# A change to a kernel

A Trainium2 kernel in Tile for eight cores. Each change is traced through the code before it is run; then its result is given, and at the end why.

## The inputs

From the reference program:

~~~python
kernel_name = 'mk_audio_tower_d1_tok_audfeat512_r4_936d05'
~~~

The reference program's inputs, by name, type and shape, before any split over the cores:

~~~text
x: bfloat16 [64, 32, 250]
L0_tok_W_ve: bfloat16 [128, 32]
L0_tok_b_ve: bfloat16 [128]
L0_tok_W_lin: bfloat16 [128, 128]
L0_tok_b_lin: bfloat16 [128]
L0_attn_w_qkv: bfloat16 [384, 128]
L0_attn_w_out: bfloat16 [128, 128]
L0_attn_b_out: bfloat16 [128]
L0_ffn_attn_w: bfloat16 [128, 1]
L0_ffn_attn_b: bfloat16 [1]
L0_ffn_gate_w: bfloat16 [128, 8]
L0_ffn_gate_b: bfloat16 [8]
L0_ffn_w1: bfloat16 [8, 128, 512]
L0_ffn_b1: bfloat16 [8, 512]
L0_ffn_w2: bfloat16 [8, 512, 128]
L0_ffn_b2: bfloat16 [8, 128]
~~~

## The kernel

This version passes the check below. Lines that stand in the diff are not repeated here, as marked.

~~~python
import math
from contextlib import ExitStack
import numpy as np
import ml_dtypes
import concourse.bass as bass
import concourse.tile as tile
from concourse import mybir
from concourse.libnrt import (
    PhysicalAddress,
    get_dma_mask_from_physical,
    logical_to_physical_core_id,
)
F32 = mybir.dt.float32
BF = mybir.dt.bfloat16
U32 = mybir.dt.uint32
ACTF = mybir.ActivationFunctionType
ALU = mybir.AluOpType
AX = mybir.AxisListType
T = 250
HT = 125
D = 128
NB = 8
NH = 8
NE = 8
ALPHA = 0.1
DECAY = -math.log(0.9)
EPS = 1e-5
def input_shard_spec():
    return {"x": (("core_a", "core_b", "hbm"), None, None)}
def _smoothing():
    a = np.zeros((T, T))
    a[0, 0] = 1.0
    for t in range(1, T):
        a[t] = (1 - ALPHA) * a[t - 1]
        a[t, t] += ALPHA
    m = 0.5 * (a + a[::-1, ::-1])
    d = np.zeros((T, T))
    for t in range(1, T):
        d[t, t] = 1.0
        d[t, t - 1] = -1.0
    return m @ d
def _consts():
    p = np.arange(128)
    eye = np.eye(128)
    cen = eye - 1.0 / 128
    mdt = _smoothing().T
    md = np.zeros((128, 2, T))
    md[:HT] = mdt.reshape(2, HT, T).transpose(1, 0, 2)
    diag = np.zeros((128, HT))
    k = np.arange(HT)
    diag[:HT] = np.exp(DECAY * np.maximum(k[:, None] - k[None, :], 0))
    q = np.arange(T)
    fq = np.zeros((128, T))
    fk = np.zeros((128, T))
    for j in range(4):
        r = 32 * j + 16
        fq[r] = 1.0
        fk[r] = np.where(q < HT, -q, 0)
        fq[r + 1] = (q >= HT)
# ... lines 60 to 70 stand in the diff
    PE, DVE, ACT, POOL, SP = nc.tensor, nc.vector, nc.scalar, nc.gpsimd, nc.sync
    out = outs[0]
    ca_np, cb_np = _consts()
    ca_d = nc.inline_tensor(ca_np, name="const_a")
    cb_d = nc.inline_tensor(cb_np, name="const_b")
    with ExitStack() as st:
        cp = st.enter_context(tc.sbuf_pool(name="consts", bufs=1))
        wk = st.enter_context(tc.sbuf_pool(name="work", bufs=2))
        ps_sc = st.enter_context(tc.psum_pool(name="ps_sc", bufs=2))
        ps_o = st.enter_context(tc.psum_pool(name="ps_o", bufs=1))
        ps_m = st.enter_context(tc.psum_pool(name="ps_m", bufs=3))
        def mt(shape, dt, name):
            return ps_m.tile(shape, dt, name=name, tag="m")
        nc.scalar.preload_act_table_set("exp_and_others")
        x_sb = cp.tile([128, 2, T], BF, name="x_sb")
        SP.dma_start(out=x_sb[:], in_=ins["x"][:, :, :].rearrange("(g b) c t -> (b c) g t", g=2))
        ca = cp.tile([128, 256 + 2 * T], BF, name="ca")
        ACT.dma_start(out=ca[:], in_=ca_d[:, :])
        ident = ca[:, 0:128]
        cen = ca[:, 128:256]
        mdt = ca[:, 256:].rearrange("p (c t) -> p c t", c=2)
        wlin = cp.tile([128, 128], BF, name="wlin")
        ACT.dma_start(out=wlin[:], in_=ins["L0_tok_W_lin"][:, :])
        wve = cp.tile([128, 32], BF, name="wve")
# ... lines 95 to 106 stand in the diff
            SP.dma_start(out=bcol[:, i:i + 1], in_=ins[nm][:].rearrange("(p o) -> p o", o=1))
        wout = cp.tile([128, 128], BF, name="wout")
        SP.dma_start(out=wout[:], in_=ins["L0_attn_w_out"][:, :])
        aw = cp.tile([128, 1], BF, name="aw")
        SP.dma_start(out=aw[:], in_=ins["L0_ffn_attn_w"][:, :])
        gw_b = cp.tile([128, NE], BF, name="gw_b")
        SP.dma_start(out=gw_b[:], in_=ins["L0_ffn_gate_w"][:, :])
        gb_b = cp.tile([128, NE], BF, name="gb_b")
        SP.dma_start(
            out=gb_b[:],
# ... lines 117 to 142 stand in the diff
        hbufs = []
        for i in range(NH_BUF):
            hb = cp.tile([128, 4, 256], BF, name=f"hbuf{i}")
            POOL.memset(hb[:, :, T:256], 0.0)
# ... lines 147 to 156 stand in the diff
        DVE.tensor_copy(wl[:], wl_ps[:])
        wve4 = cp.tile([128, 4, 32], BF, name="wve4")
        DVE.tensor_copy(wve4[:], wve[:].unsqueeze(1).to_broadcast([128, 4, 32]))
        w2_ps = mt([128, 256], F32, "w2_ps")
# ... lines 161 to 172 stand in the diff
                PE.matmul(
                    xs_ps[:, g, :], lhsT=xT[:, c, g, :], rhs=mdt[0:HT, c, :],
                    start=(g == 0 and c == 0), stop=(c == 1), skip_group_check=True,
# ... lines 176 to 193 stand in the diff
        PE.matmul(bt_ps[:, 1:2], lhsT=wl[:, 0:128], rhs=bcol[:, 0:1], start=False, stop=False, skip_group_check=True)
        PE.matmul(bt_ps[:, 1:2], lhsT=ident, rhs=bcol[:, 1:2], start=False, stop=False, skip_group_check=True)
        PE.matmul(bt_ps[:, 1:2], lhsT=ident, rhs=bcol[:, 2:3], start=False, stop=True, skip_group_check=True)
        btok = cp.tile([128, 2], BF, name="btok")
        DVE.tensor_copy(btok[:], bt_ps[:, 0:2])
        bc_ps = mt([128, 2], F32, "bc_ps")
# ... lines 200 to 221 stand in the diff
                    PE.matmul(
# ... lines 223 to 234 stand in the diff
                    PE.matmul(
                        rb_ps[:, i, c * HT:(c + 1) * HT],
# ... lines 237 to 250 stand in the diff
                b = 2 * p + i
                PE.matmul(
# ... lines 253 to 261 stand in the diff
            for g in range(2):
                PE.matmul(
# ... lines 264 to 270 stand in the diff
            )
            qp = qpads[b % NQ]
            for j in range(4):
                POOL.tensor_copy(qp[32 * j:32 * j + 32, :, j, :], q_sb[32 * j:32 * j + 32, :, :])
            k_ps = mt([128, 2, T], F32, "k_ps")
            for g in range(2):
                PE.matmul(
# ... lines 278 to 325 stand in the diff
            DVE.tensor_tensor(
# ... lines 327 to 335 stand in the diff
            r_ps = mt([128, 2, T], F32, "r_ps")
            for i in range(2):
                b = 2 * p + i
                PE.matmul(r_ps[:, i, :], lhsT=w2p[:, b % 4, 128:256], rhs=xs[:, b // 4, :],
# ... lines 340 to 364 stand in the diff
                    accum_out=pl[:, i:i + 1],
# ... lines 366 to 386 stand in the diff
                    )
                    SP.dma_start(
# ... lines 389 to 423 stand in the diff
            DVE.reciprocal(rden[:], den[:])
            if total is None:
                DVE.scalar_tensor_tensor(out=dst, in0=th[:], scalar=1.0, in1=rden[:], op0=ALU.add, op1=ALU.mult)
            else:
                DVE.scalar_tensor_tensor(out=dst, in0=th[:], scalar=1.0, in1=rden[:], op0=ALU.add, op1=ALU.mult,
                                         accum_out=total)
        def ffn_hidden(b, k):
# ... lines 431 to 443 stand in the diff
                    h_ps[:, :, 0:500].rearrange("p a (j t) -> p a j t", j=2), ACTF.Gelu,
                )
# ... lines 446 to 452 stand in the diff
                for c in range(4):
                    PE.matmul(
# ... lines 455 to 465 stand in the diff
                          start=(j == 0), stop=False, skip_group_check=True)
                PE.matmul(r_ps[:, j, :], lhsT=attnT[b][:, j::2], rhs=wo[:, 0:128],
# ... lines 468 to 481 stand in the diff
        R0 = [sum(RN[:r]) for r in range(len(RN))]
        o_sb = [cp.tile([HT, n, 256], BF, name=f"o_sb{r}") for r, n in enumerate(RN)]
        gath = [cp.tile([HT, 8, n, 256], BF, name=f"gath{r}") for r, n in enumerate(RN)]
        out_v = out[:, :, :].rearrange("(r b) (p j) o -> p r b (j o)", r=8, j=2)
        def round_of(b):
            return max(r for r in range(len(RN)) if R0[r] <= b)
# ... lines 488 to 497 stand in the diff
                        if task[0] <= 0:
                            try:
# ... lines 500 to 539 stand in the diff
            send(tc, cc, r, R0[r], n, o_sb, gath, out_v)
def send(tc, cc, r, b0, n, o_sb, gath, out_v):
    nc = tc.nc
    for arm in tc.SwitchCoreId([mybir.EngineType.Pool, mybir.EngineType.SP], n=256):
        rank = arm.logical % 8
        base = arm.logical - rank
        par = arm.node_id_4 & 1
        phys0 = logical_to_physical_core_id(base, par, trn_type="TRN2")
        if rank == 0:
            total = sum(
                bin(get_dma_mask_from_physical(logical_to_physical_core_id(base + k, par, trn_type="TRN2"), phys0)).count("1")
                for k in range(1, 8)
            )
            nc.sync.dma_start(out=out_v[:, 0, b0:b0 + n, :], in_=o_sb[r][:])
            cc.wait_entry_barrier(synchronizes=[g[:] for g in gath])
            cc.wait_inc(cc.sems[r], total, acquire=[gath[r][:]])
            for i in range(n):
                nc.sync.dma_start(out=out_v[:, 1:8, b0 + i, :], in_=gath[r][:, 1:8, i, :])
        else:
            me = int(arm) % 128
            pa = PhysicalAddress.from_phys(phys0)
            cc.remote_dma(
                gath[r][:, rank], o_sb[r][:], remote_sem=cc.sems[r], pid=pa.pnc, routing_id=pa.rid,
                dma_engine_mask=get_dma_mask_from_physical(me, phys0),
            )
~~~

## The check

Each version is built for the chip and then run in the instruction-level simulator with its race detector on. The run must end, and the outputs must be finite and agree with the reference within bounds. A version can fail by a data race, a semaphore race, a deadlock, NaN or inf, wrong values, a read of memory that it has not written, or a refusal by the build. The simulator fills memory that was never written with NaN and refuses most reads of bytes that still belong to an earlier tile. Tile gives a tile its slot at its first write; tiles of one tag take their slots in the order in which the code first writes them, while other ready work may be reordered; a deadlock over slots is found when the kernel is built. The race detector takes semaphore waits and drains, with what follows from them, as order. Queue order serves between TensorE's matmuls and transposes, except in the row-tile case below; on another engine it does not order a compute instruction's write after an earlier compute instruction's read, whatever the distance. It also counts as data races, when nothing orders them, two engines on one PSUM bank and 32-partition quadrant, reads included; two matmuls from different row tiles of one tiling mode into one bank and quadrant; and two Pool instructions in which different Q7 cores both read or both write the same 16 partitions, the cores being counted from each operand's start partition. A wait on an engine's compute instruction covers its earlier compute instructions. Most reads of SBUF or PSUM bytes last written under another tensor's name are refused, padding included.

## Change 1, to the kernel above

~~~diff
--- before.py
+++ after.py
@@ -60,11 +60,14 @@
         fk[r + 1] = np.where(q >= HT, -q, 0)
         fq[r + 2] = np.where(q < HT, -q, 0)
         fk[r + 2] = (q >= HT)
+        fk[r + 3] = 1.0
     row0 = np.zeros((128, T))
     row0[0] = 1.0
     oc = np.full((128, 2), 1.0 / 128)
+    dadd = np.zeros((128, HT))
+    dadd[:HT] = np.maximum(k[:, None] - k[None, :], 0)
     a = np.concatenate([eye, cen, md.reshape(128, 2 * T)], axis=1)
-    b = np.concatenate([diag, p[:, None], fq, fk, row0, oc], axis=1)
+    b = np.concatenate([diag, p[:, None], fq, fk, row0, oc, dadd], axis=1)
     return a.astype(ml_dtypes.bfloat16), b.astype(ml_dtypes.bfloat16)
 def kernel(tc, ins, outs):
     nc = tc.nc
@@ -95,12 +98,13 @@
         ACT.dma_start(out=wve[:], in_=ins["L0_tok_W_ve"][:, :])
         wqkv = cp.tile([128, 3, 128], BF, name="wqkv")
         SP.dma_start(out=wqkv[:], in_=ins["L0_attn_w_qkv"][:, :].rearrange("(i o) h -> o i h", i=3))
-        cb = cp.tile([128, 126 + 3 * T + 2], BF, name="cb")
+        cb = cp.tile([128, 126 + 3 * T + 2 + HT], BF, name="cb")
         SP.dma_start(out=cb[:], in_=cb_d[:, :])
         ediag = cb[0:HT, 0:HT]
         fq = cb[:, 126:126 + T]
         fk = cb[:, 126 + T:126 + 2 * T]
         row0 = cb[:, 126 + 2 * T:126 + 3 * T]
+        dadd = cb[0:HT, 126 + 3 * T + 2:]
         onec = cb[:, 126 + 3 * T:126 + 3 * T + 1]
         bcol = cp.tile([128, 3], BF, name="bcol")
         for i, nm in enumerate(["L0_tok_b_ve", "L0_tok_b_lin", "L0_attn_b_out"]):
@@ -117,26 +121,28 @@
             in_=ins["L0_ffn_gate_b"][:].rearrange("(o e) -> o e", o=1).to_broadcast([128, NE]),
         )
         w2p = cp.tile([128, 4, 256], BF, name="w2p")
-        DVE.memset(w2p[:], 0.0)
+        POOL.memset(w2p[:], 0.0)
         wq_p = cp.tile([128, 8, 32], BF, name="wq_p")
-        DVE.memset(wq_p[:], 0.0)
+        POOL.memset(wq_p[:], 0.0)
         wk_p = cp.tile([128, 8, 32], BF, name="wk_p")
-        DVE.memset(wk_p[:], 0.0)
+        POOL.memset(wk_p[:], 0.0)
         brow = cp.tile([128, 128], BF, name="brow")
-        DVE.memset(brow[:], 0.0)
+        POOL.memset(brow[:], 0.0)
         NQ = 3
         qpads, vaugs = [], []
         for i in range(NQ):
             qp = cp.tile([128, 2, 4, T], BF, name=f"qpad{i}")
-            DVE.memset(qp[:], 0.0)
+            POOL.memset(qp[:], 0.0)
             qpads.append(qp)
             va = cp.tile([HT, 2, NH, 17], BF, name=f"vaug{i}")
             DVE.memset(va[:], 1.0)
             vaugs.append(va)
+        mhalf = cp.tile([HT, 4], F32, name="mhalf")
+        DVE.memset(mhalf[:], -0.5)
         b1p = cp.tile([128, 512], BF, name="b1p")
-        POOL.memset(b1p[:], 0.0)
+        DVE.memset(b1p[:], 0.0)
         b2p = cp.tile([128, 128], BF, name="b2p")
-        POOL.memset(b2p[:], 0.0)
+        DVE.memset(b2p[:], 0.0)
         POOL.dma_start(out=b1p[0:NE, :], in_=ins["L0_ffn_b1"][:, :])
         POOL.dma_start(out=b2p[0:NE, :], in_=ins["L0_ffn_b2"][:, :])
         NH_BUF = 3
@@ -147,10 +153,12 @@
             hbufs.append(hb)
         w1s = [cp.tile([128, 512], BF, name=f"w1s{i}") for i in range(2 * NB)]
         w2s = [cp.tile([128, 4, 128], BF, name=f"w2s{i}") for i in range(2 * NB)]
-        iota = cp.tile([128, 1], F32, name="iota")
-        DVE.tensor_copy(iota[:], cb[:, 125:126])
-        fqb = cp.tile([128, NB, T], BF, name="fqb")
-        DVE.tensor_copy(fqb[:], fq.unsqueeze(1).to_broadcast([128, NB, T]))
+        xT_ps = mt([HT, 2, 2, 128], BF, "xT_ps")
+        for g in range(2):
+            for c in range(2):
+                PE.transpose(xT_ps[:, c, g, :], x_sb[:, g, c * HT:(c + 1) * HT], ident)
+        xT = cp.tile([HT, 2, 2, 128], BF, name="xT")
+        ACT.copy(xT[:], xT_ps[:])
         wl_ps = mt([128, 256], F32, "wl_ps")
         PE.matmul(wl_ps[:], lhsT=wlin[:], rhs=ca[:, 0:256], start=True, stop=True)
         wl = cp.tile([128, 256], BF, name="wl")
@@ -161,12 +169,6 @@
         PE.matmul(w2_ps[:], lhsT=wve4[:].rearrange("p a b -> p (a b)"), rhs=wl[:], start=True, stop=True)
         for s in range(4):
             DVE.tensor_copy(w2p[32 * s:32 * s + 32, s, :], w2_ps[32 * s:32 * s + 32, :])
-        xT_ps = mt([HT, 2, 2, 128], BF, "xT_ps")
-        for g in range(2):
-            for c in range(2):
-                PE.transpose(xT_ps[:, c, g, :], x_sb[:, g, c * HT:(c + 1) * HT], ident)
-        xT = cp.tile([HT, 2, 2, 128], BF, name="xT")
-        DVE.tensor_copy(xT[:], xT_ps[:])
         xs_ps = mt([128, 2, T], F32, "xs_ps")
         for g in range(2):
             for c in range(2):
@@ -176,18 +178,6 @@
                 )
         xs = cp.tile([128, 2, T], BF, name="xs")
         ACT.copy(xs[:], xs_ps[:])
-        for i, dst in enumerate([wq_p, wk_p]):
-            t_ps = mt([128, 128], F32, "wt_ps")
-            PE.matmul(t_ps[:], lhsT=wqkv[:, i, :], rhs=ident, start=True, stop=True)
-            DVE.tensor_copy(dst[:, :, 0:16], t_ps[:].rearrange("p (h d) -> p h d", h=8))
-        wv = cp.tile([128, 128], BF, name="wv")
-        t_ps = mt([128, 128], F32, "wt_ps")
-        PE.matmul(t_ps[:], lhsT=wqkv[:, 2, :], rhs=ident, start=True, stop=True)
-        DVE.tensor_copy(wv[:], t_ps[:])
-        wo_ps = mt([128, 256], F32, "wo_ps")
-        PE.matmul(wo_ps[:], lhsT=wout[:], rhs=ca[:, 0:256], start=True, stop=True)
-        wo = cp.tile([128, 256], BF, name="wo")
-        DVE.tensor_copy(wo[:], wo_ps[:])
         bt_ps = mt([128, 4], F32, "bt_ps")
         PE.matmul(bt_ps[:, 0:1], lhsT=wl[:, 0:128], rhs=bcol[:, 0:1], start=True, stop=False, skip_group_check=True)
         PE.matmul(bt_ps[:, 0:1], lhsT=ident, rhs=bcol[:, 1:2], start=False, stop=True, skip_group_check=True)
@@ -200,22 +190,40 @@
         PE.matmul(bc_ps[:], lhsT=cen, rhs=btok[:], start=True, stop=True)
         bc = cp.tile([128, 2], F32, name="bc")
         DVE.tensor_copy(bc[:], bc_ps[:])
-        br_ps = mt([1, 128], F32, "br_ps")
-        PE.matmul(br_ps[:], lhsT=btok[:, 1:2], rhs=ident, start=True, stop=True)
-        DVE.tensor_copy(brow[0:1, :], br_ps[:])
+        fqb = cp.tile([128, NB, T], BF, name="fqb")
+        def prep_qkv():
+            for i, dst in enumerate([wq_p, wk_p]):
+                t_ps = mt([128, 128], F32, "wt_ps")
+                PE.matmul(t_ps[:], lhsT=wqkv[:, i, :], rhs=ident, start=True, stop=True)
+                DVE.tensor_copy(dst[:, :, 0:16], t_ps[:].rearrange("p (h d) -> p h d", h=8))
+            t_ps = mt([128, 128], F32, "wt_ps")
+            PE.matmul(t_ps[:], lhsT=wqkv[:, 2, :], rhs=ident, start=True, stop=True)
+            DVE.tensor_copy(wv[:], t_ps[:])
+            DVE.tensor_copy(fqb[:], fq.unsqueeze(1).to_broadcast([128, NB, T]))
+        def prep_rest():
+            wo_ps = mt([128, 256], F32, "wo_ps")
+            PE.matmul(wo_ps[:], lhsT=wout[:], rhs=ca[:, 0:256], start=True, stop=True)
+            DVE.tensor_copy(wo[:], wo_ps[:])
+            br_ps = mt([1, 128], F32, "br_ps")
+            PE.matmul(br_ps[:], lhsT=btok[:, 1:2], rhs=ident, start=True, stop=True)
+            DVE.tensor_copy(brow[0:1, :], br_ps[:])
+            DVE.tensor_copy(awb[:], aw[:].to_broadcast([128, 128]))
+            DVE.tensor_copy(gw[:], gw_b[:])
+            DVE.tensor_copy(gb[:], gb_b[:])
+            DVE.tensor_copy(iota[:], cb[:, 125:126])
+        wv = cp.tile([128, 128], BF, name="wv")
+        wo = cp.tile([128, 256], BF, name="wo")
         awb = cp.tile([128, 128], BF, name="awb")
-        DVE.tensor_copy(awb[:], aw[:].to_broadcast([128, 128]))
         gw = cp.tile([128, NE], F32, name="gw")
-        DVE.tensor_copy(gw[:], gw_b[:])
         gb = cp.tile([128, NE], F32, name="gb")
-        DVE.tensor_copy(gb[:], gb_b[:])
-        mhalf = cp.tile([HT, 4], F32, name="mhalf")
-        POOL.memset(mhalf[:], -0.5)
-        def ln_center(src_ps, bias_col):
+        iota = cp.tile([128, 1], F32, name="iota")
+        def layernorm(src_ps, bias_col, dst):
             hc = wk.tile([128, 2, T], BF, name="hc", tag="hc", bufs=3)
             ACT.activation(hc[:], src_ps[:, :, :], ACTF.Identity, bias=bias_col)
+            yield 1
             sq = wk.tile([128, 2, T], BF, name="sq", tag="sq")
             POOL.tensor_tensor(out=sq[:], in0=hc[:], in1=hc[:], op=ALU.mult)
+            yield 2
             var_ps = mt([HT, 4], F32, "var_ps")
             for i in range(2):
                 for c in range(2):
@@ -223,12 +231,12 @@
                         var_ps[:, 2 * i + c:2 * i + c + 1], lhsT=sq[:, i, c * HT:(c + 1) * HT],
                         rhs=onec, start=(i == 0 and c == 0), stop=True, skip_group_check=True,
                     )
-            return hc, var_ps
-        def ln_scale(hc, var_ps, dst):
+            yield 1
             var = wk.tile([HT, 4], F32, name="var", tag="var")
             DVE.tensor_scalar(out=var[:], in0=var_ps[:], scalar1=EPS, scalar2=None, op0=ALU.add)
             rs = wk.tile([HT, 4], BF, name="rs", tag="rs")
             POOL.tensor_tensor(out=rs[:], in0=var[:], in1=mhalf[:], op=ALU.pow)
+            yield 2
             rb_ps = mt([128, 2, T], F32, "rb_ps")
             for i in range(2):
                 for c in range(2):
@@ -237,14 +245,15 @@
                         lhsT=rs[:, 2 * i + c:2 * i + c + 1].to_broadcast([HT, 128]),
                         rhs=ident[0:HT, 0:HT], start=(i == 0 and c == 0), stop=True, skip_group_check=True,
                     )
+            yield 1
             DVE.tensor_tensor(out=dst[:], in0=hc[:], in1=rb_ps[:, :, :], op=ALU.mult)
         n1 = [cp.tile([128, 2, T], BF, name=f"n1_{p}") for p in range(NB // 2)]
         n2 = [cp.tile([128, 2, T], BF, name=f"n2_{p}") for p in range(NB // 2)]
         attnT = [cp.tile([128, T], BF, name=f"attnT{b}") for b in range(NB)]
-        b1c = [cp.tile([128, 4], F32, name=f"b1c{b}") for b in range(NB)]
-        ohs = [cp.tile([128, 2], BF, name=f"oh{b}") for b in range(NB)]
-        gts = [cp.tile([128, 2], F32, name=f"g{b}") for b in range(NB)]
-        idxs = [cp.tile([128, 8], U32, name=f"idx{b}") for b in range(NB)]
+        oh = cp.tile([128, NB, 2], BF, name="oh")
+        b1c = cp.tile([128, 4, NB], F32, name="b1c")
+        gts = cp.tile([128, NB, 2], F32, name="gts")
+        idx = cp.tile([128, NB, 8], U32, name="idx")
         def stage_ln1(p):
             h_ps = mt([128, 2, T], F32, "h_ps")
             for i in range(2):
@@ -253,9 +262,9 @@
                     h_ps[:, i, :], lhsT=w2p[:, b % 4, 128:256], rhs=xs[:, b // 4, :],
                     start=(i == 0), stop=True, skip_group_check=True,
                 )
-            st1 = ln_center(h_ps, bc[:, 0:1])
-            yield 2
-            ln_scale(*st1, n1[p])
+            yield 1
+            yield from layernorm(h_ps, bc[:, 0:1], n1[p])
+        qkv = {}
         def stage_qkv(b):
             nT = n1[b // 2][:, b % 2, :]
             q_ps = mt([128, 2, T], F32, "q_ps")
@@ -264,7 +273,8 @@
                     q_ps[:, g, :], lhsT=wq_p[:, 4 * g:4 * g + 4, :].rearrange("p a b -> p (a b)"), rhs=nT,
                     start=(g == 0), stop=True, skip_group_check=True,
                 )
-            q_sb = wk.tile([128, 2, T], BF, name="q_sb", tag="q_sb", bufs=3)
+            yield 1
+            q_sb = wk.tile([128, 2, T], BF, name="q_sb", tag="q_sb")
             DVE.scalar_tensor_tensor(
                 out=q_sb[:], in0=q_ps[:], scalar=1.0 / (4.0 * DECAY),
                 in1=fqb[:, b, :].unsqueeze(1).to_broadcast([128, 2, T]), op0=ALU.mult, op1=ALU.add,
@@ -278,48 +288,75 @@
                     k_ps[:, g, :], lhsT=wk_p[:, 4 * g:4 * g + 4, :].rearrange("p a b -> p (a b)"), rhs=nT,
                     start=(g == 0), stop=True, skip_group_check=True,
                 )
+            yield 1
             k_sb = wk.tile([128, 2, T], BF, name="k_sb", tag="k_sb", bufs=3)
             DVE.tensor_tensor(
                 out=k_sb[:], in0=k_ps[:], in1=fk.unsqueeze(1).to_broadcast([128, 2, T]), op=ALU.add
             )
+            va = vaugs[b % NQ]
+            qkv[b] = (qp, k_sb, va)
             v_ps = mt([HT, 2, 128], F32, "v_ps")
             for c in range(2):
                 PE.matmul(
                     v_ps[:, c, :], lhsT=nT[:, c * HT:(c + 1) * HT], rhs=wv[:],
                     start=(c == 0), stop=True, skip_group_check=True,
                 )
-            va = vaugs[b % NQ]
+            yield 1
             DVE.tensor_copy(va[:, :, :, 0:16], v_ps[:].rearrange("p c (h d) -> p c h d", h=8))
-            return qp, k_sb, va
-        def stage_attn(b, qp, k_sb, va):
-            po = ps_o.tile([128, 2, NH, 17], F32, name="po", tag="po")
-            for c in range(2):
-                for g in range(2):
-                    if c or g:
-                        yield
-                    sc = ps_sc.tile([128, 2, 512], F32, name="sc", tag="sc")
-                    for jj in range(2):
-                        PE.matmul(
-                            sc[0:HT, jj, 0:500], lhsT=k_sb[:, g, c * HT:(c + 1) * HT],
-                            rhs=qp[:, g, 2 * jj:2 * jj + 2, :].rearrange("p a t -> p (a t)"),
-                            start=True, stop=True,
-                        )
-                    pt = wk.tile([HT, 4, T], BF, name="pt", tag="pt", bufs=3)
-                    ACT.activation(
-                        pt[:].rearrange("p (a j) t -> p a (j t)", a=2), sc[0:HT, :, 0:500], ACTF.Exp, scale=DECAY
+        tiles = {}
+        outs_ps = {}
+        def score(t):
+            b, c, g = t // 4, t // 2 % 2, t % 2
+            qp, k_sb, _ = qkv[b]
+            sc = ps_sc.tile([128, 2, 512], F32, name="sc", tag="sc")
+            for jj in range(2):
+                PE.matmul(
+                    sc[0:HT, jj, 0:500], lhsT=k_sb[:, g, c * HT:(c + 1) * HT],
+                    rhs=qp[:, g, 2 * jj:2 * jj + 2, :].rearrange("p a t -> p (a t)"),
+                    start=True, stop=not diag_on_pe(t), skip_group_check=True,
+                )
+            if diag_on_pe(t):
+                for jj in range(2):
+                    PE.matmul(
+                        sc[0:HT, jj, 0:500].rearrange("p (a t) -> p a t", a=2)[:, :, c * HT:(c + 1) * HT],
+                        lhsT=ident[0:HT, 0:HT], rhs=dadd.unsqueeze(1).to_broadcast([HT, 2, HT]),
+                        start=False, stop=True, skip_group_check=True,
                     )
-                    DVE.tensor_tensor(
-                        out=pt[:, :, c * HT:(c + 1) * HT], in0=pt[:, :, c * HT:(c + 1) * HT],
-                        in1=ediag.unsqueeze(1).to_broadcast([HT, 4, HT]), op=ALU.mult,
+            tiles[t] = sc
+        def diag_on_pe(t):
+            return t // 2 % 2 == 1
+        def expo(t):
+            sc = tiles[t]
+            pt = wk.tile([HT, 4, T], BF, name="pt", tag="pt", bufs=5)
+            ACT.activation(
+                pt[:].rearrange("p (a j) t -> p a (j t)", a=2), sc[0:HT, :, 0:500], ACTF.Exp, scale=DECAY
+            )
+            tiles[t] = pt
+        def diag(t):
+            if diag_on_pe(t):
+                return
+            c = t // 2 % 2
+            pt = tiles[t]
+            DVE.tensor_tensor(
+                out=pt[:, :, c * HT:(c + 1) * HT], in0=pt[:, :, c * HT:(c + 1) * HT],
+                in1=ediag.unsqueeze(1).to_broadcast([HT, 4, HT]), op=ALU.mult,
+            )
+        def pv(t):
+            b, c, g = t // 4, t // 2 % 2, t % 2
+            va = qkv[b][2]
+            if t % 4 == 0:
+                outs_ps[b] = ps_o.tile([128, 2, NH, 17], F32, name="po", tag="po")
+            po, pt = outs_ps[b], tiles.pop(t)
+            for j in range(4):
+                h = 4 * g + j
+                for qc in range(2):
+                    PE.matmul(
+                        po[:, qc, h, :], lhsT=pt[:, j, 122 * qc:122 * qc + 128], rhs=va[:, c, h, :],
+                        start=(c == 0 and g == 0 and j == 0 and qc == 0), stop=(c == 1),
+                        skip_group_check=True,
                     )
-                    for j in range(4):
-                        h = 4 * g + j
-                        for qc in range(2):
-                            PE.matmul(
-                                po[:, qc, h, :], lhsT=pt[:, j, 122 * qc:122 * qc + 128], rhs=va[:, c, h, :],
-                                start=(c == 0 and g == 0 and j == 0 and qc == 0), stop=(c == 1),
-                                skip_group_check=True,
-                            )
+        def attn_out(b):
+            po = outs_ps.pop(b)
             rec = wk.tile([128, 2, NH], F32, name="rec", tag="rec")
             DVE.reciprocal(rec[:], po[:, :, :, 16])
             a_sb = wk.tile([128, 2, NH, 16], BF, name="a_sb", tag="a_sb")
@@ -327,9 +364,11 @@
                 out=a_sb[:], in0=po[:, :, :, 0:16], in1=rec[:].unsqueeze(3).to_broadcast([128, 2, NH, 16]),
                 op=ALU.mult,
             )
+            yield 1
             at_ps = mt([128, 2, 128], BF, "at_ps")
             for qc in range(2):
                 PE.transpose(at_ps[:, qc, :], a_sb[:, qc].rearrange("p h d -> p (h d)"), ident)
+            yield 1
             DVE.tensor_copy(attnT[b][:, 0:HT], at_ps[:, 0, 0:HT])
             DVE.tensor_copy(attnT[b][:, HT:T], at_ps[:, 1, 3:128])
         def stage_post(p, late):
@@ -340,25 +379,31 @@
                           start=(i == 0), stop=False, skip_group_check=True)
                 PE.matmul(r_ps[:, i, :], lhsT=wo[:, 128:256], rhs=attnT[b][:],
                           start=False, stop=True, skip_group_check=True)
-            st2 = ln_center(r_ps, bc[:, 1:2])
-            yield 2
-            ln_scale(*st2, n2[p])
+            yield 1
+            yield from layernorm(r_ps, bc[:, 1:2], n2[p])
+            yield 1
             s_ps = mt([128, 2, T], F32, "s_ps")
             PE.matmul(s_ps[:].rearrange("p a t -> p (a t)"), lhsT=awb[:],
                       rhs=n2[p][:].rearrange("p a t -> p (a t)"), start=True, stop=True)
+            yield 1
             mx_s = wk.tile([128, 2], F32, name="mx_s", tag="mx_s")
             DVE.tensor_reduce(out=mx_s[:], in_=s_ps[:], axis=AX.X, op=ALU.max)
             nm = wk.tile([128, 2], F32, name="nm", tag="nm")
             DVE.tensor_scalar(out=nm[:], in0=mx_s[:], scalar1=-0.5 if late else -1.0, scalar2=None, op0=ALU.mult)
-            yield 2
+            yield 1
             ee = wk.tile([128, 2, T], F32, name="ee", tag="ee")
             se = wk.tile([128, 2], F32, name="se", tag="se")
+            ths = []
+            for i in range(2):
+                if late:
+                    ths.append(half_tanh(s_ps[:, i, :], nm[:, i:i + 1], T))
+                else:
+                    ACT.activation(ee[:, i, :], s_ps[:, i, :], ACTF.Exp, bias=nm[:, i:i + 1], accum_out=se[:, i:i + 1])
+            yield 1
             pl = wk.tile([128, 2], F32, name="pl", tag="pl")
             for i in range(2):
                 if late:
-                    exp_by_tanh(ee[:, i, :], s_ps[:, i, :], nm[:, i:i + 1], se[:, i:i + 1], T)
-                else:
-                    ACT.activation(ee[:, i, :], s_ps[:, i, :], ACTF.Exp, bias=nm[:, i:i + 1], accum_out=se[:, i:i + 1])
+                    exp_of_tanh(ee[:, i, :], ths[i], se[:, i:i + 1], T)
                 junk = wk.tile([128, T], F32, name="junk", tag="junk")
                 DVE.scalar_tensor_tensor(
                     out=junk[:], in0=n2[p][:, i, :], scalar=1.0, in1=ee[:, i, :], op0=ALU.mult, op1=ALU.mult,
@@ -366,21 +411,24 @@
                 )
             rse = wk.tile([128, 2], F32, name="rse", tag="rse")
             DVE.reciprocal(rse[:], se[:])
-            pn = wk.tile([128, 2], F32, name="pn", tag="pn")
-            DVE.tensor_tensor(out=pn[:], in0=pl[:], in1=rse[:], op=ALU.mult)
-            lg_ps = mt([128, 2, NE], F32, "lg_ps")
-            for i in range(2):
-                PE.matmul(lg_ps[:, i, :], lhsT=pn[:, i:i + 1].to_broadcast([128, 128]), rhs=gw[:],
+            DVE.tensor_tensor(out=pn[:, 2 * p:2 * p + 2], in0=pl[:], in1=rse[:], op=ALU.mult)
+        pn = cp.tile([128, NB], F32, name="pn")
+        def stage_gate(bs):
+            n, b0 = len(bs), bs[0]
+            lg_ps = mt([128, n, NE], F32, "lg_ps")
+            for i, b in enumerate(bs):
+                PE.matmul(lg_ps[:, i, :], lhsT=pn[:, b:b + 1].to_broadcast([128, 128]), rhs=gw[:],
                           start=(i == 0), stop=True, skip_group_check=True)
-            lg = wk.tile([128, 2, NE], F32, name="lg", tag="lg")
-            DVE.tensor_tensor(out=lg[:], in0=lg_ps[:], in1=gb[:].unsqueeze(1).to_broadcast([128, 2, NE]), op=ALU.add)
-            mx = wk.tile([128, 2, 8], F32, name="mx", tag="mx")
-            for i in range(2):
-                b = 2 * p + i
+            yield 1
+            lg = wk.tile([128, n, NE], F32, name="lg", tag=f"lg{n}")
+            DVE.tensor_tensor(out=lg[:], in0=lg_ps[:], in1=gb[:].unsqueeze(1).to_broadcast([128, n, NE]), op=ALU.add)
+            mx = wk.tile([128, n, 8], F32, name="mx", tag=f"mx{n}")
+            for i, b in enumerate(bs):
                 DVE.max(mx[:, i, :], lg[:, i, :])
-                DVE.max_index(idxs[b][:], mx[:, i, :], lg[:, i, :])
+            for i, b in enumerate(bs):
+                DVE.max_index(idx[:, b, :], mx[:, i, :], lg[:, i, :])
                 for k in range(2):
-                    e = SP.value_load(idxs[b][0:1, k:k + 1], min_val=0, max_val=NE - 1)
+                    e = SP.value_load(idx[0:1, b, k:k + 1], min_val=0, max_val=NE - 1)
                     SP.dma_start(
                         out=w1s[2 * b + k][:],
                         in_=ins["L0_ffn_w1"][bass.ds(e, 1), :, :].rearrange("e d h -> d (e h)"),
@@ -389,35 +437,40 @@
                         out=w2s[2 * b + k][:],
                         in_=ins["L0_ffn_w2"][bass.ds(e, 1), :, :].rearrange("e (p c) o -> p (e c) o", c=4),
                     )
-                idf = wk.tile([128, 2], F32, name="idf", tag="idf")
-                DVE.tensor_copy(idf[:], idxs[b][:, 0:2])
-                DVE.tensor_scalar(out=ohs[b][:], in0=idf[:], scalar1=iota[:], scalar2=None, op0=ALU.is_equal)
-                bs_ps = mt([128, 4], F32, "bs_ps")
-                for c in range(4):
-                    PE.matmul(bs_ps[:, c:c + 1], lhsT=b1p[:, c::4], rhs=ohs[b][:, 1:2],
-                              start=(c == 0), stop=True, skip_group_check=True)
-                DVE.tensor_copy(b1c[b][:], bs_ps[:])
-            df = wk.tile([128, 2, 8], F32, name="df", tag="df")
-            DVE.tensor_tensor(out=df[:], in0=mx[:], in1=mx[:, :, 0:1].to_broadcast([128, 2, 8]), op=ALU.subtract)
-            yield 2
-            ex = wk.tile([128, 2, 8], F32, name="ex", tag="ex")
-            exp_by_tanh(ex[:].rearrange("p a e -> p (a e)"), df[:].rearrange("p a e -> p (a e)"), None, None, 16)
-            z = wk.tile([128, 2], F32, name="z", tag="z")
+            df = wk.tile([128, n * 8], F32, name="df", tag=f"df{n}")
+            DVE.tensor_tensor(out=df[:].rearrange("p (a e) -> p a e", a=n), in0=mx[:],
+                              in1=mx[:, :, 0:1].to_broadcast([128, n, 8]), op=ALU.subtract)
+            idf = wk.tile([128, n, 2], F32, name="idf", tag=f"idf{n}")
+            DVE.tensor_copy(idf[:], idx[:, b0:b0 + n, 0:2])
+            DVE.tensor_scalar(out=oh[:, b0:b0 + n, :], in0=idf[:], scalar1=iota[:], scalar2=None, op0=ALU.is_equal)
+            yield 1
+            th = half_tanh(df[:], None, n * 8)
+            bs_ps = mt([128, 4, n], F32, "bs_ps")
+            for c in range(4):
+                PE.matmul(bs_ps[:, c, :], lhsT=b1p[:, c::4], rhs=oh[:, b0:b0 + n, 1],
+                          start=(c == 0), stop=True, skip_group_check=True)
+            yield 1
+            DVE.tensor_copy(b1c[:, :, b0:b0 + n], bs_ps[:])
+            ex = wk.tile([128, n, 8], F32, name="ex", tag=f"ex{n}")
+            exp_of_tanh(ex[:].rearrange("p a e -> p (a e)"), th, None, n * 8)
+            z = wk.tile([128, n], F32, name="z", tag=f"z{n}")
             DVE.tensor_reduce(out=z[:], in_=ex[:], axis=AX.X, op=ALU.add)
-            z2 = wk.tile([128, 2], F32, name="z2", tag="z2")
+            z2 = wk.tile([128, n], F32, name="z2", tag=f"z2{n}")
             DVE.tensor_tensor(out=z2[:], in0=ex[:, :, 0], in1=ex[:, :, 1], op=ALU.add)
-            z3 = wk.tile([128, 2], F32, name="z3", tag="z3")
+            z3 = wk.tile([128, n], F32, name="z3", tag=f"z3{n}")
             DVE.scalar_tensor_tensor(out=z3[:], in0=z[:], scalar=1e-9, in1=z2[:], op0=ALU.mult, op1=ALU.add)
-            rz = wk.tile([128, 2], F32, name="rz", tag="rz")
+            rz = wk.tile([128, n], F32, name="rz", tag=f"rz{n}")
             DVE.reciprocal(rz[:], z3[:])
-            for i in range(2):
-                DVE.tensor_scalar(out=gts[2 * p + i][:], in0=ex[:, i, 0:2], scalar1=rz[:, i:i + 1], scalar2=None, op0=ALU.mult)
-        def exp_by_tanh(dst, src, half_bias, total, n):
+            DVE.tensor_tensor(out=gts[:, b0:b0 + n, :], in0=ex[:, :, 0:2],
+                              in1=rz[:].unsqueeze(2).to_broadcast([128, n, 2]), op=ALU.mult)
+        def half_tanh(src, half_bias, n):
             th = wk.tile([128, n], F32, name="th", tag=f"th{n}")
             if half_bias is None:
                 ACT.activation(th[:], src, ACTF.Tanh, scale=0.5)
             else:
                 ACT.activation(th[:], src, ACTF.Tanh, scale=0.5, bias=half_bias)
+            return th
+        def exp_of_tanh(dst, th, total, n):
             den = wk.tile([128, n], F32, name="den", tag=f"den{n}")
             DVE.tensor_scalar(out=den[:], in0=th[:], scalar1=-1.0, scalar2=1.0, op0=ALU.mult, op1=ALU.add)
             rden = wk.tile([128, n], F32, name="rden", tag=f"rden{n}")
@@ -431,13 +484,15 @@
             nT = n2[b // 2][:, b % 2, :]
             w1k = w1s[2 * b + k]
             h_ps = ps_sc.tile([128, 2, 512], F32, name="h_ps", tag="sc")
-            h_sb = hbufs[(2 * b + k) % NH_BUF]
             for c in range(4):
                 o = h_ps[:, c // 2, (c % 2) * T:(c % 2) * T + T]
                 PE.matmul(o, lhsT=w1k[:, c::4], rhs=nT, start=(c % 2 == 0), stop=(k == 1), skip_group_check=True)
                 if k == 0:
-                    PE.matmul(o, lhsT=b1p[:, c::4], rhs=ohs[b][:, 0:1].to_broadcast([128, T]),
+                    PE.matmul(o, lhsT=b1p[:, c::4], rhs=oh[:, b, 0:1].to_broadcast([128, T]),
                               start=False, stop=True, skip_group_check=True)
+            return h_ps
+        def ffn_gelu(b, k, h_ps):
+            h_sb = hbufs[(2 * b + k) % NH_BUF]
             if k == 0:
                 ACT.activation(
                     h_sb[:, :, 0:T].rearrange("p (a j) t -> p a j t", a=2),
@@ -446,7 +501,7 @@
             else:
                 for c in range(4):
                     ACT.activation(h_sb[:, c, 0:T], h_ps[:, c // 2, (c % 2) * T:(c % 2) * T + T], ACTF.Gelu,
-                                   bias=b1c[b][:, c:c + 1])
+                                   bias=b1c[:, c, b:b + 1])
             return h_sb
         def ffn_out(b, k, h_sb, y_ps):
             for j in range(2):
@@ -455,11 +510,9 @@
                         y_ps[:, k, j, :], lhsT=h_sb[:, c, j::2], rhs=w2s[2 * b + k][:, c, :],
                         start=(k == 0 and c == 0 and j == 0), stop=False, skip_group_check=True,
                     )
-                PE.matmul(y_ps[:, k, j, :], lhsT=ohs[b][:, k:k + 1].to_broadcast([128, 128]), rhs=b2p[:],
+                PE.matmul(y_ps[:, k, j, :], lhsT=oh[:, b, k:k + 1].to_broadcast([128, 128]), rhs=b2p[:],
                           start=False, stop=True, skip_group_check=True)
-        def ffn_combine(b, y_ps):
-            eo = wk.tile([HT, 2, 256], BF, name="eo", tag="eo")
-            ACT.activation(eo[:], y_ps[0:HT].rearrange("p k j o -> p k (j o)"), ACTF.Gelu)
+        def ffn_residual(b):
             r_ps = mt([HT, 2, 128], F32, "r1_ps")
             for j in range(2):
                 PE.matmul(r_ps[:, j, :], lhsT=xs[:, b // 4, j::2], rhs=w2p[:, b % 4, 0:128],
@@ -468,14 +521,20 @@
                           start=False, stop=False, skip_group_check=True)
                 PE.matmul(r_ps[:, j, :], lhsT=row0[:, 0:HT], rhs=brow[:],
                           start=False, stop=True, skip_group_check=True)
+            return r_ps
+        def ffn_gelu_out(y_ps):
+            eo = wk.tile([HT, 2, 256], BF, name="eo", tag="eo")
+            ACT.activation(eo[:], y_ps[0:HT].rearrange("p k j o -> p k (j o)"), ACTF.Gelu)
+            return eo
+        def ffn_combine(b, eo, r_ps):
             acc = wk.tile([HT, 256], F32, name="acc", tag="acc")
             DVE.scalar_tensor_tensor(
-                out=acc[:], in0=eo[:, 0, :], scalar=gts[b][0:HT, 0:1], in1=r_ps[:].rearrange("p j o -> p (j o)"),
+                out=acc[:], in0=eo[:, 0, :], scalar=gts[0:HT, b, 0:1], in1=r_ps[:].rearrange("p j o -> p (j o)"),
                 op0=ALU.mult, op1=ALU.add,
             )
             r = round_of(b)
             DVE.scalar_tensor_tensor(
-                out=o_sb[r][:, b - R0[r], :], in0=eo[:, 1, :], scalar=gts[b][0:HT, 1:2], in1=acc[:],
+                out=o_sb[r][:, b - R0[r], :], in0=eo[:, 1, :], scalar=gts[0:HT, b, 1:2], in1=acc[:],
                 op0=ALU.mult, op1=ALU.add,
             )
         RN = [2, 2, 2, 1, 1]
@@ -488,10 +547,11 @@
         with tc.collective(
             replica_groups=[list(range(8))], shared_outs=[g[:] for g in gath], sems=len(RN)
         ) as cc:
-            with tc.manual_schedule(engines={mybir.EngineType.Activation}):
+            E = mybir.EngineType
+            with tc.manual_schedule(engines={E.Activation, E.PE, E.DVE, E.Pool}):
                 side = []
-                def start(gen):
-                    side.append([0, gen])
+                def start(gen, delay=0):
+                    side.append([delay, gen])
                 def tick():
                     for task in list(side):
                         task[0] -= 1
@@ -500,40 +560,74 @@
                                 task[0] = next(task[1])
                             except StopIteration:
                                 side.remove(task)
-                for _ in stage_ln1(0):
-                    pass
-                qkv = {0: stage_qkv(0)}
-                start(stage_ln1(1))
-                for b in range(NB):
-                    att = stage_attn(b, *qkv.pop(b))
-                    for t in range(4):
-                        if b == 0 and t == 1:
-                            qkv[1] = stage_qkv(1)
-                        if t == 0 and b % 2 == 1 and b // 2 + 2 < NB // 2:
-                            start(stage_ln1(b // 2 + 2))
-                        if t == 1 and b % 2 == 0 and b > 0:
-                            start(stage_post(b // 2 - 1, False))
-                        tick()
-                        next(att, None)
-                        if t == 3 and b + 2 < NB:
-                            qkv[b + 2] = stage_qkv(b + 2)
-                while side:
+                def drain(gen):
+                    for _ in gen:
+                        pass
+                def gate_after(p, late, bs):
+                    yield from stage_post(p, late)
+                    yield 1
+                    yield from stage_gate(bs)
+                ln0, ln1 = stage_ln1(0), stage_ln1(1)
+                next(ln0)
+                next(ln0)
+                prep_qkv()
+                next(ln1)
+                while next(ln0, None):
+                    next(ln1)
+                start(ln1)
+                drain(stage_qkv(0))
+                NT = 4 * NB
+                POST_AT = {8 * p + 12: p for p in range(NB // 2)}
+                score(0)
+                t = 0
+                while t < NT + 2:
+                    if t == 0:
+                        start(stage_qkv(1))
+                    if t == 1:
+                        prep_rest()
+                    if t in (0, 8):
+                        start(stage_ln1(2 if t == 0 else 3))
+                    if t % 4 == 3 and t // 4 + 2 < NB:
+                        start(stage_qkv(t // 4 + 2))
+                    if t + 1 < NT:
+                        score(t + 1)
+                    if t < NT:
+                        expo(t)
+                    if t >= 5 and (t - 5) % 4 == 0:
+                        start(attn_out((t - 5) // 4))
+                    if t in POST_AT:
+                        p = POST_AT[t]
+                        start(gate_after(p, p >= 2, [2 * p, 2 * p + 1]))
+                    if 0 <= t - 1 < NT:
+                        diag(t - 1)
+                    if 0 <= t - 2 < NT:
+                        pv(t - 2)
                     tick()
-                pend = None
-                for b in range(NB):
-                    y_ps = mt([128, 2, 2, 128], F32, "y_ps")
-                    for k in range(2):
-                        if b == 0 and k == 1:
-                            start(stage_post(NB // 2 - 1, True))
-                        tick()
-                        h_sb = ffn_hidden(b, k)
-                        ffn_out(b, k, h_sb, y_ps)
-                        if k == 0 and pend is not None:
-                            ffn_combine(*pend)
-                            finish_batch(tc, cc, pend[0], RN, R0, o_sb, gath, out_v)
-                    pend = (b, y_ps)
-                ffn_combine(*pend)
-                finish_batch(tc, cc, pend[0], RN, R0, o_sb, gath, out_v)
+                    t += 1
+                units = [(b, k) for b in range(NB) for k in range(2)]
+                ys, hps, hsb, eos, res = {}, {}, {}, {}, {}
+                for u in range(len(units) + 4):
+                    if u == 1:
+                        start(gate_after(3, True, [6, 7]))
+                    if u < len(units):
+                        hps[u] = ffn_hidden(*units[u])
+                    if 0 <= u - 1 < len(units):
+                        hsb[u - 1] = ffn_gelu(*units[u - 1], hps.pop(u - 1))
+                    if u >= 4 and u % 2 == 0 and (u - 4) // 2 < NB:
+                        b = (u - 4) // 2
+                        eos[b] = ffn_gelu_out(ys.pop(b))
+                        res[b] = ffn_residual(b)
+                    if 0 <= u - 2 < len(units):
+                        b, k = units[u - 2]
+                        if k == 0:
+                            ys[b] = mt([128, 2, 2, 128], F32, "y_ps")
+                        ffn_out(b, k, hsb.pop(u - 2), ys[b])
+                    tick()
+                    tick()
+                    if u >= 4 and u % 2 == 0 and (u - 4) // 2 < NB:
+                        b = (u - 4) // 2
+                        ffn_combine(b, eos.pop(b), res.pop(b))
+                        finish_batch(tc, cc, b, RN, R0, o_sb, gath, out_v)
 def finish_batch(tc, cc, b, RN, R0, o_sb, gath, out_v):
     for r, n in enumerate(RN):
         if b == R0[r] + n - 1:
~~~

### Trace

1. Hunks in diff order.
 - `_consts`: `fk[r + 3] = 1.0`, and `dadd` appended to `b`.
 - `cb` widened by HT, with a `dadd` view.
 - Memsets of `w2p`, `wq_p`, `wk_p`, `brow`, `qp` go to Pool; those of `mhalf`, `b1p`, `b2p` go to DVE.
 - `xT` moves earlier and is copied by ACT.
 - `prep_qkv` and `prep_rest` take over parts of the setup.
 - `layernorm`, `stage_qkv`, `attn_out`, `stage_post` and `stage_gate` become generators using PSUM tag `m` (3 slots).
 - `oh`, `b1c`, `gts`, `idx`, `pn` become shared tiles.
 - Attention splits into `score/expo/diag/pv` (tag `sc` 2 slots, `po` 1, `pt` 5).
 - FFN is pipelined, and `manual_schedule` now covers ACT, PE, DVE and Pool.

2. Constants. Columns are 125 + 1 + 3·250 + 2 = 878, then 125 for `dadd`; the view starts at 126+750+2 = 878. Right. Does `fk[r+3]=1` change scores? Row r+3 of q is zero from the `wq_p` padding, and `fq[r+3]` is never set, so it adds 0. The bias of the printed rows is -k or -q, and the diagonal block adds max(k-q,0). The `dadd` matmul computes identity.T @ dadd, key on partition and query on column, before `scale=DECAY`. That equals multiplying by `ediag`. Integers up to 124 are exact in bf16.

3. Accumulation in `score`. Each `jj` owns one bank (512 F32). `start=True` writes 500 columns; the `dadd` matmul with `start=False` covers 2×125 of those columns on the same partitions. The Trainium skill's PSUM page states that a matmul without `first_mm` adds where the bit is set; the bits are set by the first. K=125 and K=128 both start at row 0, and output starts at partition 0. Closed.

4. Pool memset of `qp`, then Pool copies. `POOL.memset(qp[:])` starts at partition 0, so partitions 32-47 belong to core 2; `POOL.tensor_copy(qp[32 * j:...])` starts at 32, counted as core 0. Different cores write the same bytes. Is there an order? The copy waits for `q_sb` (DVE), which waits for `q_ps` (PE), which reads `n1[0]` (DVE), which reads `rb_ps` (PE), which waits for `rs`, a Pool instruction behind the dependency-free memsets. A wait on `rs` covers earlier Pool compute instructions. For all three pads the memset precedes that `rs`. The cores are thus ordered; later copies to one pad use the same cores. Closed.

5. Other moved memsets: `w2p`, `wq_p`, `wk_p`, `brow` are then written by DVE, a cross-engine tracked dependency. `b1p` and `b2p` are DVE then a Pool DMA, likewise. `mhalf` is DVE, read by Pool. `wv`, `wo`, `fqb`, `iota`, `gw`, `gb`, `awb` are written in `prep_qkv` (before `stage_qkv(0)`) or `prep_rest` (t=1); the first readers of the latter come in `gate_after(0)` from t=12.

6. Side timing. `ln0` finishes with `n1[0]`; `ln1` has then reached `rs`. At t=0 it writes `rb_ps`, at t=1 `n1[1]`. `stage_qkv(1)`: t=0 q, t=1 `q_sb` and k, t=2 `k_sb`, `qkv[1]` and v, t=3 `va`. `score(4)` is at t=3, `pv(4)` at t=6. `stage_qkv(2)` starts at t=3 and sets its entry at t=5, before `score(8)` at t=7. `n1[2]` is done at t=8, needed at t=11; `n1[3]` at t=16, needed at t=19. No read comes before its write.

7. `po`, `sc`, `pt`. `pv(4b+3)` and the read in `attn_out(b)` are both in iteration 4b+5, with the tick after the `pv`; `pv(4b+4)` is in 4b+6, so the single `po` slot is released by earlier code. `score(t+1)` needs the slot of `expo(t-1)`, one iteration earlier. `pt` lives from t to t+2: 3 of 5 slots.

8. Slots of `m` at the start. The tick at t=0 writes `rb_ps` (ln1), `q_ps(1)` and `h_ps(2)`: three live. At t=1 `prep_rest()` comes before the tick and writes `wo_ps`. Does this hang? `wo_ps` needs a slot. The DVE readers of `rb_ps` and `q_ps` are behind `DVE.tensor_copy(wo[:], wo_ps[:])` in DVE order, so they cannot free one. `h_ps(2)` is read by ACT in `ACT.activation(hc[:], src_ps...)`. ACT order before it is `expo(0)`, `expo(1)`; `score(1)` was issued in t=0 before the tick. `hc` has 3 slots and only `hc(1)` can still be live beside it. So ACT frees the `h_ps(2)` slot, PE writes `wo_ps`, DVE copies it, `br_ps` follows in the freed slot, and the rest proceeds. With slots taken from any free one there is no cycle; the margin is a single slot.

9. Slots of `m` later. `stage_qkv` holds one at t mod 4 = 3, 0, 1; `attn_out` one at mod 2; a gate started at s holds s, s+4, s+7, s+9 to s+10, s+13, s+15. At t=12: `ln1(3)` var, a q/k tile, `r_ps` = 3. At t=20: 2. Never a fourth here.

10. FFN: two ticks per u, tick numbers 34+2u and 35+2u. Gate 2 started at 28, gate 3 at 36. At u=4: `y[0]` is freed by `ffn_gelu_out` before `y[1]`; live are `r1[0]`, `y[1]`, `lg`. Tick 42 reads `lg`; tick 43 writes `bs_ps` (gate 2) and then `rb_ps` (gate 3), a fourth tile. PE waits. The next DVE instructions after that tick are `ffn_combine(0)`, which needs `eo`, `gts` and `r1[0]`, all produced ahead of the blocked matmul. It releases `r1[0]`. No cycle. At u=6 live are `r1[1]`, `y[2]`, `s_ps`; at u=8 `r1[2]`, `y[3]`, `bs_ps`: three.

11. Data for the FFN. Gate 1 writes `oh` at tick 34, used at u=4; gate 2 at 42 (u=4), used at u=8; gate 3 at 50 (u=8), used at u=12. `gts` for batches 6 and 7 is written at tick 52 (u=9), used from u=16. `attnT[7]` is written at tick 35, read at 36. `hps` takes `sc` slots with `ffn_gelu(u-1)` one step behind: u=2 needs `gelu(0)` from u=1. Closed.

12. Shapes of the shared tiles. `bs_ps[:, c, :]` is [128, 2], rhs `oh[:, b0:b0+n, 1]` is [128, 2], copy to `b1c[:, :, b0:b0+n]` is [128,4,2]. `half_tanh(df[:], None, 16)` and `exp_of_tanh` give (1+th)/(1-th), which is exp. Late `nm` uses -0.5 to match `scale=0.5`. Each DVE instruction here has at most one PSUM tensor input, and SBUF inputs start at partition 0. Pool reads only SBUF.

13. Sends. Gate 3's `SP.value_load` follows the first send (u=6) in code. On rank 0 SP may wait there for the peers, but the peers' round 0 needs nothing from rank 0's later work, apart from an entry barrier already passed in that send. No Pool arithmetic is left after gate 3's `rs` at u=3. No cycle seen.

14. Weighing. Nothing found is certain to fail. The riskiest access is `wo_ps` at t=1 with three live `m` tiles; it is closed by the ACT read of `h_ps(2)` ahead of any blocked DVE work. Next is the Pool memset of `qp`, closed by the wait on `rs`. The forecast is a pass, with deadlock over `m` as the remaining risk.

Verdict before the run: it passes the check (chance of passing: 73 in 100).

### Result

The version passed the check.

## Why change 1 passed

A near version read memory that it had not written, or went out of bounds:

~~~text
concourse.bass_interp.WorkerFailure: Worker process crashed during simulation: 1 (exit code 1), 2 (exit code 1), 3 (exit code 1), 4 (exit code 1), 5 (exit code 1), 6 (exit code 1), 7 (exit code 1), 8 (exit code 1)
Worker 1 raised RuntimeError: Attempt to read data for sbuf tensor attnT1_254 (id: 87) accessed memory that's uninitialized
(The other workers' errors are in this exception's `raised`, and on stderr.)
~~~

From that version to this one:

~~~diff
--- before.py
+++ after.py
@@ -566,7 +566,6 @@
                 def gate_after(p, late, bs):
                     yield from stage_post(p, late)
-                    if bs:
-                        yield 1
-                        yield from stage_gate(bs)
+                    yield 1
+                    yield from stage_gate(bs)
                 ln0, ln1 = stage_ln1(0), stage_ln1(1)
                 next(ln0)
@@ -579,5 +578,5 @@
                 drain(stage_qkv(0))
                 NT = 4 * NB
-                POST_AT = {8 * p + 9: p for p in range(NB // 2)}
+                POST_AT = {8 * p + 12: p for p in range(NB // 2)}
                 score(0)
                 t = 0
@@ -595,20 +594,19 @@
                     if t < NT:
                         expo(t)
-                    if t >= 6 and (t - 6) % 4 == 0:
-                        start(attn_out((t - 6) // 4))
+                    if t >= 5 and (t - 5) % 4 == 0:
+                        start(attn_out((t - 5) // 4))
                     if t in POST_AT:
                         p = POST_AT[t]
-                        start(gate_after(p, p >= 2, {1: [0, 1, 2, 3], 2: [4, 5]}.get(p)))
-                    tick()
+                        start(gate_after(p, p >= 2, [2 * p, 2 * p + 1]))
                     if 0 <= t - 1 < NT:
                         diag(t - 1)
                     if 0 <= t - 2 < NT:
                         pv(t - 2)
+                    tick()
                     t += 1
-                start(attn_out(NB - 1))
                 units = [(b, k) for b in range(NB) for k in range(2)]
                 ys, hps, hsb, eos, res = {}, {}, {}, {}, {}
                 for u in range(len(units) + 4):
-                    if u == 2:
+                    if u == 1:
                         start(gate_after(3, True, [6, 7]))
                     if u < len(units):
@@ -625,4 +623,5 @@
                             ys[b] = mt([128, 2, 2, 128], F32, "y_ps")
                         ffn_out(b, k, hsb.pop(u - 2), ys[b])
+                    tick()
                     tick()
                     if u >= 4 and u % 2 == 0 and (u - 4) // 2 < NB:
~~~

The place that the message points to is `stage_post(p, ...)`, whose first step reads `attnT[b][:]` for both batches of the pair. The deciding rule is Tile's: it orders a read only after writes traced earlier, so `attn_out(2p+1)` must be emitted before it.

`start(attn_out((t - 5) // 4))` launches batch 1 at t=9. Its three steps run in the ticks of t=9, 10 and 11, and the last writes `attnT[1]`. `POST_AT = {8 * p + 12: p ...}` starts the reader at t=12. For pair p the write is at 8p+11 and the read at 8p+12. Pair 3 starts under `if u == 1:`. `attn_out(7)` starts at t=33 and finishes in the second tick of u=0, so this margin is one tick too.

The near version had `8 * p + 9` with `attn_out` launched at 4b+6. Batch 0 was written at t=8, but the post started at t=9, before `attn_out(1)` started at t=10 and wrote at t=12. The message names `attnT1`, which fits. It does not name the instruction; likely it is the `r_ps` matmul with `rhs=attnT[b][:]`.

Moving `tick()` behind `pv(t - 2)` lets the launch at 4b+5 read a `po` that `pv(4b+3)` has completed in that same iteration.

On a chip. No chip run of this version is shown, and a pass in the simulator leaves that open.

The trace in hindsight. The forecast was right. No step that the verdict rests on is false; step 1 only misdescribes `stage_post`, which does not become a generator here: it already yielded before the change. Steps 7 and 11 carry the point: `po` is complete in iteration 4b+5, and "`attnT[7]` is written at tick 35, read at 36" recounts correctly. The same test for pairs 0 to 2 (write 8p+11, read 8p+12) was left out, though the near version failed exactly there. Steps 8 to 10, on the three `m` slots, recount correctly: ACT frees `h_ps(2)`, and `ffn_combine(0)` frees `r1[0]`. The pass settles the doubt about a deadlock over `m`, and the possible SP wait in step 13. Step 8's "slots taken from any free one" assumed how the builder gives out slots.

To carry over. When straight-line stages become generators advanced by a tick, compute for every pair the tick of the producer's last write and of the consumer's first read. Include the first and last pair, and where `tick()` stands relative to the direct calls.
